# A change to a kernel

A Trainium2 kernel in raw Bass for eight cores. Each change is traced through the code before it is run; then its result is given, and at the end why.

## The inputs

The reference program's inputs, by name, type and shape, before any split over the cores:

~~~text
x: float32 [32, 128, 160]
ctx_2048: float32 [32, 128, 256]
L0_xattn_a1_wq: float32 [160, 1280]
L0_xattn_a1_wk: float32 [160, 1280]
L0_xattn_a1_wv: float32 [160, 1280]
L0_xattn_a1_wo: float32 [1280, 160]
L0_xattn_a1_bo: float32 [160]
L0_xattn_a2_wq: float32 [160, 1280]
L0_xattn_a2_wk: float32 [256, 1280]
L0_xattn_a2_wv: float32 [256, 1280]
L0_xattn_a2_wo: float32 [1280, 160]
L0_xattn_a2_bo: float32 [160]
L0_xattn_ff_w1: float32 [160, 1280]
L0_xattn_ff_b1: float32 [1280]
L0_xattn_ff_w2: float32 [640, 160]
L0_xattn_ff_b2: float32 [160]
L0_xattn_ln1_g: float32 [160]
L0_xattn_ln1_b: float32 [160]
L0_xattn_ln2_g: float32 [160]
L0_xattn_ln2_b: float32 [160]
L0_xattn_ln3_g: float32 [160]
L0_xattn_ln3_b: float32 [160]
L1_xattn_Wq: float32 [160, 160]
L1_xattn_Wk: float32 [160, 256]
L1_xattn_Wv: float32 [160, 256]
L1_xattn_Wk_ip: float32 [160, 256]
L1_xattn_Wv_ip: float32 [160, 256]
L1_xattn_Wo: float32 [160, 160]
L1_xattn_bo: float32 [160]
~~~

## The kernel

This version passes the check below. Parts that the changes do not touch are left out, as marked.

~~~python
from contextlib import ExitStack
import concourse.bass as bass
from concourse import mybir
F32 = mybir.dt.float32
F32R = mybir.dt.float32r
ACT = mybir.ActivationFunctionType
ALU = mybir.AluOpType
AX = mybir.AxisListType
CORES = 8
P = 128
B, N, C = 32 // CORES, 128, 160
T = B * N
CR = C - P
CTX = 256
KC = CTX // P
# ... lines 16 to 18 left out
FF = 4 * C
FT = FF // P
EPS = 1e-5
SCALE = float(DH) ** -0.5
VCH = 512
VCHUNKS = -(-INNER // VCH)
# ... lines 25 to 28 left out
QH = 32 // D1
Q1 = H1 // QH
W1 = B * Q1
SEGS = [(0, TEXT), (TEXT, N)]
GROUP_W = 2
OGROUPS = -(-Q1 // GROUP_W)
LAG_T, LAG_O = 3, 4
STEPS = PAIRS + LAG_O
UNITS = 2 * PAIRS
CTX_AT = 3
K_AHEAD = 2
V_LATE = {(0, 1): (0, 0), (0, 2): (0, 1), (0, 4): (1, 0), (0, 5): (1, 1), (0, 7): (2, 0), (0, 8): (2, 1), (1, 8): (2, 0), (1, 9): (2, 1)}
# ... lines 41 to 51 stand in the diff
def weight_chunks():
    order = [("k1", 0, 256), ("q1", 0, 256), ("v1", 0, 512), ("k1", 256, HALF), ("q1", 256, HALF), ("v1", 512, 1024),
             ("k1", HALF, INNER), ("q1", HALF, INNER), ("v1", 1024, INNER)]
    for name in ("k2", "v2", "q2", "w1"):
        order += [(name, 0, HALF), (name, HALF, INNER)]
# ... lines 57 to 62 left out
EARLY = 12
# ... lines 64 to 68 left out
CHUNKS_A_STEP = 2
# ... lines 70 to 72 left out
HT = T // 2
KEYS_AT = {(0, FT - 2): (2,), (0, FT - 1): (3,), (1, 0): (4,)}
# ... lines 75 to 92 left out
A_AT, B_AT = places(bank_tiles("q", "gate")), places(bank_tiles("k", "value"))
def v_slot(a, c):
    return (a + c) % 2
def build(nc, x_d, ctx_d, weights_d, rests_d, wo1, wo2, w2, b1_cols, rows, l1_kv, l1_wq, l1_wo, ident_d, mask_d, spread_d, out_d):
    es = ExitStack()
    with es:
        def sb(name, shape, dt=F32):
            return es.enter_context(nc.sbuf_tensor(name, shape, dt))
        def sem(name):
            return es.enter_context(nc.semaphore(name))
# ... lines 103 to 118 left out
        ident = sb("ident", [P, P])
        mask = sb("mask", [P, QH + 2 + Q1 * 32])
        spread = sb("spread", [P, OGROUPS, P])
# ... lines 122 to 124 left out
        head_mask, seg_mask, sum_cols = mask[:, 0:QH], mask[:, QH:QH + 2], mask[:, QH + 2:QH + 2 + Q1 * 32]
# ... lines 126 to 133 left out
        V = sb("V", [P, 2, B, VCH])
        prob = sb("prob", [P, 2, 2, T])
        pT = sb("pT", [P, 2, T])
        oT = sb("oT", [P, T])
# ... lines 138 to 140 left out
        nmx = sb("nmx", [P, 2, 2, B])
        den = sb("den", [P, 2, 2, B])
# ... lines 143 to 147 left out
        v_flat = V[:, :, :, :].rearrange("p a b n -> p (a b n)")
        hT = v_flat[:, 0:FT * T].rearrange("p (t n) -> p t n", t=FT)
        c_hi, c_lo = c_all[:, 0, :, :], c_all[:, 1, :, :]
        v_end = 2 * B * VCH
        gl = pT
        wo = [strA[:, :].rearrange("p (t n) -> p t n", n=C), strB[:, :].rearrange("p (t n) -> p t n", n=C)]
        kv_w0 = strA[:, FT * C:FT * C + 4 * C]
        kv_w = [t.rearrange("p (s n) -> p s n", s=2) for t in (kv_w0, kv_w1[:, :])]
        UNIT = Q1 * P
        kv_raw = [t[:, :, :].rearrange("p k n -> p (k n)")[:, UNIT:UNIT + 2 * C] for t in (qT, kT)]
        kv_raw += [v_flat[:, v_end - (i + 1) * 2 * C:v_end - i * 2 * C] for i in range(2)]
        assert max(B * VCH + UNIT, FT * T) <= v_end - 2 * 2 * C and UNIT + 2 * C <= 2 * T
        q_stack = [t.rearrange("p (g s d) -> p g s d", g=Q1, s=4) for t in
                   (strB[:, 2 * C:2 * C + UNIT], strB[:, 2 * C + UNIT:2 * C + 2 * UNIT], v_flat[:, B * VCH:B * VCH + UNIT],
                    staging[:, 2 * T:2 * T + UNIT])]
        k_stack = [t[:, :, :].rearrange("p k n -> p (k n)")[:, 0:UNIT].rearrange("p (g s d) -> p g s d", g=Q1, s=4)
                   for t in (qT, kT)]
        c_text, c_ip = (staging[:, i * KC * T:(i + 1) * KC * T].rearrange("p (k b n) -> p k b n", k=KC, b=B) for i in range(2))
        kT1 = staging[:, 2 * KC * T:2 * KC * T + W1 * N]
        wo3_at = 2 * KC * T + W1 * N
        wo3 = staging[:, wo3_at:wo3_at + OGROUPS * C].rearrange("p (k n) -> p k n", n=C)
        vx = [vz[:, i * H1 * 32:(i + 1) * H1 * 32] for i in range(2)]
        kbd = [split[name][i][:, k * T:(k + 1) * T] for name in ("k1", "v1") for i in range(2) for k in range(2)]
        qT1 = c_all[:, :, :, :].rearrange("p s k n -> p (s k) n")
        prob1 = prob[:, :, :, :].rearrange("p a h (q n) -> p (a h) q n", q=QH)
        wq_main = strB[:, 0:C]
        assert 2 * T + UNIT <= 2 * KC * T
# ... lines 175 to 196 stand in the diff
            sem(n) for n in ("ident_in", "ln1_in", "ln1_full", "rows_in", "const_in", "ctx_in", "wA_in", "wB_in", "kv1_in", "stored"))
        x_in = [sem(f"x_in{i}") for i in range(2)]
        stage_in = [sem(f"stage_in{i}") for i in range(SLOTS)]
        hi_done = [sem(f"hi_done{i}") for i in range(SLOTS)]
        lo_done = [sem(f"lo_done{i}") for i in range(SLOTS)]
        pool_const = sem("pool_const")
        stats_done, mv_ready, var_eps, rstd_ready, centred, scaled, ext_ready, nT_full, nhi_done, nlo_done, n_ready = (
            sem(n) for n in ("stats_done", "mv_ready", "var_eps", "rstd_ready", "centred", "scaled", "ext_ready", "nT_full",
                             "nhi_done", "nlo_done", "n_ready"))
        cT_full, chi_done, c_ready, cm_ready = (
            sem(n) for n in ("cT_full", "chi_done", "c_ready", "cm_ready"))
        a_full, b_full, a_done, b_done = (sem(n) for n in ("a_full", "b_full", "a_done", "b_done"))
        s_full, m_done, e_done, r_done, norm_done, t_full, t_done, o_full, o_done = (
            sem(n) for n in ("s_full", "m_done", "e_done", "r_done", "norm_done", "t_full", "t_done", "o_full", "o_done"))
        y_full, x_done, xb_ready = sem("y_full"), sem("x_done"), sem("xb_ready")
        xT_full, xT_done, khi_done, k_split, kT_full, kT1_done, kbd_done, v1_done = (
            sem(n) for n in ("xT_full", "xT_done", "khi_done", "k_split", "kT_full", "kT1_done", "kbd_done", "v1_done"))
        q_full, qhi_done, q_split, qT_full, qT1_done = (
            sem(n) for n in ("q_full", "qhi_done", "q_split", "qT_full", "qT1_done"))
# ... lines 216 to 221 stand in the diff
            name, part, c0, c1 = CHUNKS[i]
            k = i % SLOTS
            return staging[0:3 * CR if part == "rest" else P, k * HALF:k * HALF + c1 - c0]
        def hi_part(i):
            name, part, c0, c1 = CHUNKS[i]
# ... lines 227 to 237 left out
        def _(sp_eng):
# ... lines 239 to 258 left out
            sp_eng.dma_start(row[:, :, :], rows[2:10].unsqueeze(0).broadcast_to([P, 8, C])).then_inc(rows_in, 16)
            for i in range(LAYER_1, len(CHUNKS)):
                load(i)
                if i == CONST_AT:
                    sp_eng.dma_start(mask[:, :], mask_d).then_inc(const_in, 16)
                    sp_eng.dma_start(spread[:, :, :], spread_d).then_inc(const_in, 16)
# ... lines 265 to 269 left out
            sp_eng.dma_start(wo[0][:, 0:FT, :], w2.rearrange("(t p) n -> p t n", p=P)).then_inc(wA_in, 16)
# ... lines 271 to 273 left out
            sp_eng.dma_start(wo3, l1_wo.rearrange("k p n -> p k n")).then_inc(wo3_in, 16)
# ... lines 275 to 277 left out
            for b in range(B):
                sp_eng.wait_ge(x3_done, b + 1)
# ... lines 280 to 282 left out
        def _(pool):
# ... lines 284 to 297 left out
            def root(k):
                n, b0, b1 = PARTS[k]
                pool.wait_ge(mv_ready, B * n + b1)
                pool.tensor_tensor(rstd[:, 0, b0:b1], mv[:, b0:b1, 1], eps_t[:, b0:b1], ALU.add).then_inc(var_eps, 1)
                pool.wait_ge(var_eps, k + 1)
                pool.tensor_tensor(rstd[:, 1, b0:b1], rstd[:, 0, b0:b1], minus_half[:, b0:b1], ALU.pow).then_inc(rstd_ready, 1)
            def residual(f):
# ... lines 305 to 310 left out
                pool.tensor_tensor(xb[:, :, :], xc[:, :, :],
                                   row[:, 4 + f, :].unsqueeze(1).broadcast_to([P, B, C]), ALU.add).then_inc(xb_ready, 1)
            def normalise(u):
                for hh in range(2):
                    pool.wait_ge(r_done, 2 * u + hh + 1)
                    v = prob[:, u % 2, hh, :].rearrange("p (b n) -> p b n", b=B)
                    pool.tensor_tensor(v, v, rden[:, u % 2, hh, :].unsqueeze(2).broadcast_to([P, B, N]),
                                       ALU.mult).then_inc(norm_done, 1)
# ... lines 319 to 350 left out
            def key_halves(b):
                if b % 2 == 0:
                    pool.wait_ge(a_done, A_AT["kv", b] + 1)
                else:
                    pool.wait_ge(b_done, B_AT["kv", b] + 1)
                if b >= K_STACKS:
                    pool.wait_ge(kT_full, (Q1 * (b - K_STACKS + 1) - 1) // QGROUP + 1)
                k = kv_raw[b][:, 0:C].rearrange("p (g d) -> p g d", g=Q1).unsqueeze(2).broadcast_to([P, Q1, 2, 32])
                stack = k_stack[b % K_STACKS]
                pool.tensor_tensor(stack[:, :, 0:4:2, :].bitcast(F32R), k,
                                   zero.unsqueeze(2).unsqueeze(3).broadcast_to([P, Q1, 2, 32]), ALU.add).then_inc(khi_done, 1)
                pool.wait_ge(khi_done, b + 1)
                pool.tensor_tensor(stack[:, :, 1:4:2, :], k, stack[:, :, 0:4:2, :], ALU.subtract).then_inc(k_split, 1)
            def value_parts(b):
                pool.wait_ge(vx_zero, 1)
                if b >= 2:
                    pool.wait_ge(av1_full, Q1 * (b - 1))
                for first in range(GROUP_W):
                    count = len(range(first, Q1, GROUP_W))
                    v = kv_raw[b][:, C:2 * C].rearrange("p (g h d) -> p g h d", h=QH, d=D1)[:, first::GROUP_W]
                    for sg in range(2):
                        to = vx[b % 2].rearrange("p (g h r) -> p g h r", h=QH, r=32)[:, first::GROUP_W]
                        r0 = (2 * first + sg) * D1
                        last = pool.tensor_tensor(to[:, :, :, r0:r0 + D1], v,
                                                  seg_mask[:, sg:sg + 1].unsqueeze(2).unsqueeze(3).broadcast_to([P, count, QH, D1]),
                                                  ALU.mult)
                last.then_inc(v1_done, 1)
            def block_keys(w):
                pool.wait_ge(kT1_done, w // QGROUP + 1)
                if w >= KBD_SLOTS:
                    pool.wait_ge(s1_full, w - KBD_SLOTS + 1)
                pool.tensor_tensor(kbd[w % KBD_SLOTS].rearrange("p (h n) -> p h n", h=QH),
                                   kT1[:, w * N:(w + 1) * N].unsqueeze(1).broadcast_to([P, QH, N]),
                                   head_mask.unsqueeze(2).broadcast_to([P, QH, N]), ALU.mult).then_inc(kbd_done, 1)
# ... lines 385 to 390 left out
                key_halves(b)
            pool.wait_ge(const_in, 16 * 3)
            for w in range(KBD_SLOTS):
                block_keys(w)
                if w == 1:
# ... lines 396 to 405 stand in the diff
                act.wait_ge(stage_in[i % SLOTS], 16 * (i // SLOTS + 1))
                nc.scalar.activation(hi_part(i), slot(i), ACT.Copy).then_inc(hi_done[i % SLOTS], 1)
            def norm_halves(k):
                n, b0, b1 = PARTS[k]
                t = slice(b0 * N, b1 * N)
                act.wait_ge(nT_full, 2 * k + 1)
                nc.scalar.activation(n_hi[:, t], norm_banks[k][0][:, t], ACT.Copy).then_inc(nhi_done, 1)
                act.wait_ge(nT_full, 2 * k + 2)
                nc.scalar.activation(n_rest[0:3 * CR, t], norm_banks[k][1][0:3 * CR, t], ACT.Copy).then_inc(nhi_done, 1)
            def v_copy_a(a, c, j):
                n = min(VCH, INNER - c * VCH)
                act.wait_ge(a_full, A_AT["v", a, c, j] + 1)
                nc.scalar.activation(V[:, v_slot(a, c), 2 * j, 0:n], pA[:, 0:n], ACT.Copy).then_inc(a_done, 1)
            def q_copy(a, p):
                act.wait_ge(a_full, A_AT["q", a, p] + 1)
                if a * PAIRS + p >= 2:
                    act.wait_ge(s_full, 2 * (a * PAIRS + p - 1))
                nc.scalar.activation(qT[:, p % 2, :], pA[:, :], ACT.Copy, scale=SCALE).then_inc(a_done, 1)
            def t_copies(a, p):
                u = a * PAIRS + p
                for hh in range(2):
# ... lines 427 to 431 left out
                    nc.scalar.activation(pT[:, hh, :], pT_[:, :], ACT.Copy).then_inc(t_done, 1)
            def exps(a, p):
                u = a * PAIRS + p
                for hh in range(2):
# ... lines 436 to 438 left out
                    for b in range(B):
                        last = nc.scalar.activation(prob[:, u % 2, hh, b * N:(b + 1) * N], pS[hh][:, b * N:(b + 1) * N],
# ... lines 441 to 443 left out
            def kv_copy(b):
                if b % 2 == 0:
                    act.wait_ge(a_full, A_AT["kv", b] + 1)
                else:
                    act.wait_ge(b_full, B_AT["kv", b] + 1)
                bank = (pA, pB)[b % 2]
                nc.scalar.activation(kv_raw[b][:, 0:C], bank[:, 0:C], ACT.Copy, scale=SCALE1)
                nc.scalar.activation(kv_raw[b][:, C:2 * C], bank[:, C:2 * C],
                                     ACT.Copy).then_inc((a_done, b_done)[b % 2], 1)
            nc.scalar.dma_start(ident[:, :], ident_d).then_inc(ident_in, 16)
            nc.scalar.dma_start(ln1[:, :], rows[0:2].rearrange("r c -> (r c)").unsqueeze(0)).then_inc(ln1_in, 16)
# ... lines 455 to 463 left out
            for a in range(2):
                if a == 1:
                    for c, j in ((0, 0), (0, 1), (1, 0), (1, 1)):
# ... lines 467 to 469 left out
                        act.wait_ge(b_full, B_AT["v", 1, c, j] + 1)
                        nc.scalar.activation(V[:, v_slot(1, c), 2 * j + 1, :], pB[:, :], ACT.Copy).then_inc(b_done, 1)
                for s in range(STEPS):
# ... lines 473 to 477 left out
                    if a == 0 and s == CTX_AT:
                        for kc in range(KC):
                            act.wait_ge(cT_full, kc + 1)
                            nc.scalar.activation(c_hi[:, kc, :], pY[kc][:, :], ACT.Copy).then_inc(chi_done, 1)
# ... lines 482 to 487 left out
            def key_copy(j):
                act.wait_ge(kT_full, j + 1)
                nc.scalar.activation(kT1[:, j * T:(j + 1) * T], pS[j % 2][:, :], ACT.Copy).then_inc(kT1_done, 1)
            nc.scalar.activation(warm[:, 1:2], warm[:, 0:1], ACT.Gelu)
            def gate(h, t):
                k = h * FT + t
                act.wait_ge(a_full, A_AT["gate", h, t] + 1)
                if k == 0:
                    act.wait_ge(const_in, 16 * 3)
                if k >= 2:
                    act.wait_ge(b_done, B_AT["value", (k - 2) // FT, (k - 2) % FT] + 1)
                nc.scalar.activation(gl[:, k % 2, 0:HT], pA[:, 0:HT], ACT.Gelu, bias=b1c[:, FT + t:FT + t + 1]).then_inc(a_done, 1)
                for j in KEYS_AT.get((h, t), ()):
                    key_copy(j)
            def input_copies(i):
                act.wait_ge(xT_full, i + 1)
                t = slice(i * HT, (i + 1) * HT)
                nc.scalar.activation(xT[:, t], x_banks[i][:, 0:HT], ACT.Copy)
                nc.scalar.activation(xTr[:, t], x_banks[i][0:CR, HT:T], ACT.Copy).then_inc(xT_done, 1)
# ... lines 507 to 513 stand in the diff
                q = q_at[b].rearrange("p (g d) -> p g d", g=Q1).unsqueeze(2).broadcast_to([P, Q1, 2, 32])
                nc.scalar.activation(q_stack[b][:, :, 0:2, :].bitcast(F32R), q, ACT.Copy).then_inc(qhi_done, 1)
            for b in range(len(KV_AT), B):
                kv_copy(b)
            norm_halves(2)
            key_copy(0)
            for t in range(FT):
                gate(0, t)
# ... lines 522 to 524 left out
            for t in range(FT):
                gate(1, t)
                if t == 0:
                    input_copies(0)
                if t == 1:
                    for b in range(2):
                        query_high(b)
# ... lines 532 to 561 stand in the diff
                return nc.tensor.matmul(out, l, r, start=start, stop=stop, skip_group_check=True)
            waited = set()
            def weights_ready(name, cols):
                for i, (n, _, c0, c1) in enumerate(CHUNKS):
                    if n == name and c0 < cols.stop and cols.start < c1 and i not in waited:
                        waited.add(i)
                        pe.wait_ge(lo_done[i % SLOTS], i // SLOTS + 1)
            def terms(name, cols, toks, by_token):
                if name in ("k2", "v2"):
                    hi, lo = split[name]
                    pairs = [(w[:, kc, cols], c[:, kc, toks]) for kc in range(KC)
                             for w, c in ((hi, c_hi), (hi, c_lo), (lo, c_hi))]
                else:
                    hi, lo, rest = split[name]
                    pairs = [(hi[:, cols], n_hi[:, toks]), (lo[:, cols], n_hi[:, toks]), (hi[:, cols], n_lo[:, toks]),
                             (rest[:, cols], n_rest[0:3 * CR, toks])]
                return [(t, w) if by_token else (w, t) for w, t in pairs]
            def product(out, passes, norm):
                for i, (l, r) in enumerate(passes):
# ... lines 581 to 587 left out
                    last = mm(out, l, r, i == 0, i == len(passes) - 1)
                return last
            def into_a(i, name, cols, toks=slice(0, T), by_token=False, n=T, norm=None):
                weights_ready(name, cols)
                if i > 0:
                    pe.wait_ge(a_done, i)
                product(pA[:, 0:n], terms(name, cols, toks, by_token), norm).then_inc(a_full, 1)
            def into_b(i, name, cols, toks=slice(0, T), by_token=False, n=T, norm=None):
                weights_ready(name, cols)
                if i > 0:
                    pe.wait_ge(b_done, i)
                product(pB[:, 0:n], terms(name, cols, toks, by_token), norm).then_inc(b_full, 1)
# ... lines 600 to 627 left out
            def scores(a, p):
                u = a * PAIRS + p
                pe.wait_ge(a_done, A_AT["q", a, p] + 1)
                pe.wait_ge(b_done, B_AT["k", a, p] + 1)
# ... lines 632 to 640 left out
            def weigh(a, p):
# ... lines 642 to 645 left out
                pe.wait_ge(a_done, A_AT["v", a, p // 4, 1] + 1)
                pe.wait_ge(b_done, B_AT["v", a, p // 4, 1] + 1)
# ... lines 648 to 666 left out
            def keys_values(b, kc):
# ... lines 668 to 671 left out
                bank, done, full, at = (pA, a_done, a_full, A_AT) if b % 2 == 0 else (pB, b_done, b_full, B_AT)
                if kc == 0:
                    pe.wait_ge(done, at["kv", b])
# ... lines 675 to 678 left out
            def key_transposes(j):
# ... lines 680 to 683 left out
                pe.wait_ge(k_split, (QGROUP * j + QGROUP - 1) // Q1 + 1)
# ... lines 685 to 690 left out
            for i in range(WARM_UP):
                nc.tensor.transpose(pS0[:, 0:P], ident[:, :], ident[:, :])
                if i == ROW_AT:
                    pe.wait_ge(pool_const, 4)
                    pe.wait_ge(ln1_in, 16)
                    mm(pS1[:, 0:2 * C], ones[:, :], ln1[:, :], True, True).then_inc(ln1_full, 1)
# ... lines 697 to 741 left out
            def feed_forward(h, t):
                toks = slice(h * HT, (h + 1) * HT)
                if t < FT:
                    into_a(A_AT["gate", h, t], "w1", slice(FF + t * P, FF + (t + 1) * P), toks, n=HT,
                           norm=2 + h if t == 0 else None)
                    into_b(B_AT["value", h, t], "w1", slice(t * P, (t + 1) * P), toks, n=HT)
                for j in KEYS_AT.get((h, t), ()):
                    key_transposes(j)
                if t >= 1:
                    pe.wait_ge(b_done, B_AT["value", h, t - 1] + 1)
                    pe.wait_ge(n_ready, len(PARTS))
                    for b in range(2 * h, 2 * h + 2):
                        last = mm(yout(b), hT[:, t - 1, b * N:(b + 1) * N], wo[0][:, t - 1, :],
                                  t == 1 and b % 2 == 0, t == FT)
                    if t == FT:
# ... lines 757 to 764 stand in the diff
                    last = nc.tensor.transpose(x_banks[i][0:CR, (2 + k) * N:(3 + k) * N], xc[:, 2 * i + k, P:C], ident[:, :])
                last.then_inc(xT_full, 1)
            def queries(b):
                if b % 2 == 0:
                    pe.wait_ge(xT_done, b // 2 + 1)
                if b == 0:
                    pe.wait_ge(kT1_done, GROUPS)
                    pe.wait_ge(wB_in, 16 * 3)
                t = slice(b * N, (b + 1) * N)
                mm(q_at[b], xT[:, t], wq_main, b < 3, False)
# ... lines 775 to 783 stand in the diff
                    last = nc.tensor.transpose(qT_at[j][:, k * N:(k + 1) * N], q_stack[b][:, g, :, :].rearrange("p s d -> p (s d)"),
# ... lines 785 to 798 stand in the diff
            norm_transposes(2)
            key_transposes(0)
            for t in range(FT + 1):
                feed_forward(0, t)
# ... lines 803 to 805 left out
            for t in range(FT):
                feed_forward(1, t)
# ... lines 808 to 812 left out
                if t == 2:
                    query_transposes(0)
                if t == 3:
                    for w in range(2):
# ... lines 817 to 883 stand in the diff
                dve.wait_ge(hi_done[i % SLOTS], i // SLOTS + 1)
                lo, raw, hi = lo_operands(i)
                nc.vector.tensor_tensor(lo, raw, hi, ALU.subtract).then_inc(lo_done[i % SLOTS], 1)
            def high(i):
                dve.wait_ge(stage_in[i % SLOTS], 16 * (i // SLOTS + 1))
                if CHUNKS[i][0] == "w1" and CHUNKS[i - 1][0] != "w1":
                    dve.wait_ge(a_full, A_AT["q", 0, PAIRS - 1] + 1)
# ... lines 891 to 900 left out
            def norm_row(i):
                return pS1[:, i * C:(i + 1) * C] if i < 2 else row[:, i - 2, :]
            def norm_centre(k):
                n, b0, b1 = PARTS[k]
                for b in range(b0, b1):
                    dve.wait_ge(mv_ready, B * n + b + 1)
                    nc.vector.scalar_tensor_tensor(out=n_ext[:, b, 0:C], in0=xc[:, b, :], scalar=mv[:, b, 0:1],
                                                   in1=norm_row(2 * n), op0=ALU.subtract, op1=ALU.mult).then_inc(centred, 1)
            def norm_scale(k):
                n, b0, b1 = PARTS[k]
                dve.wait_ge(rstd_ready, k + 1)
                for b in range(b0, b1):
                    dve.wait_ge(centred, B * n + b + 1)
                    nc.vector.scalar_tensor_tensor(out=n_ext[:, b, 0:C], in0=n_ext[:, b, 0:C], scalar=rstd[:, 1, b:b + 1],
                                                   in1=norm_row(2 * n + 1), op0=ALU.mult, op1=ALU.add).then_inc(scaled, 1)
                    if b % 2 == 1:
                        dve.wait_ge(scaled, B * n + b + 1)
                        nc.vector.tensor_copy(n_ext[:, b - 1:b + 1, C:C + 2 * CR].rearrange("p b (s c) -> p b s c", s=2),
                                              n_ext[:, b - 1:b + 1, P:C].unsqueeze(2).broadcast_to([P, 2, 2, CR])).then_inc(
# ... lines 920 to 929 left out
            def v_copy_b(a, c, j):
                n = min(VCH, INNER - c * VCH)
                dve.wait_ge(b_full, B_AT["v", a, c, j] + 1)
                nc.vector.tensor_copy(V[:, v_slot(a, c), 2 * j + 1, 0:n], pB[:, 0:n]).then_inc(b_done, 1)
            def v_copies(a, c, j):
                n = min(VCH, INNER - c * VCH)
                dve.wait_ge(a_full, A_AT["v", a, c, j] + 1)
                nc.vector.tensor_copy(V[:, v_slot(a, c), 2 * j, 0:n], pA[:, 0:n]).then_inc(a_done, 1)
                v_copy_b(a, c, j)
            def k_copy(a, p):
                dve.wait_ge(b_full, B_AT["k", a, p] + 1)
                if a * PAIRS + p >= 2:
                    dve.wait_ge(s_full, 2 * (a * PAIRS + p - 1))
                nc.vector.tensor_copy(kT[:, p % 2, :], pB[:, :]).then_inc(b_done, 1)
# ... lines 944 to 949 left out
            def reciprocals(a, p):
                u = a * PAIRS + p
                for hh in range(2):
# ... lines 953 to 955 left out
                    nc.vector.reciprocal(rden[:, u % 2, hh, :], den[:, u % 2, hh, :]).then_inc(r_done, 1)
            def t_copy(a, p, hh):
# ... lines 958 to 961 left out
                nc.vector.tensor_copy(pT[:, hh, :], pT_[:, :]).then_inc(t_done, 1)
            def o_copy(a, p):
                dve.wait_ge(o_full, a * PAIRS + p + 1)
                nc.vector.tensor_copy(oT[:, :], pO[:, :]).then_inc(o_done, 1)
# ... lines 966 to 983 left out
            def split_chunks(s):
                first = EARLY + (s - 1) * CHUNKS_A_STEP
# ... lines 986 to 1029 left out
            def hidden(h, t):
                k = h * FT + t
                dve.wait_ge(b_full, B_AT["value", h, t] + 1)
                dve.wait_ge(a_done, A_AT["gate", h, t] + 1)
                nc.vector.scalar_tensor_tensor(out=hT[:, t, h * HT:(h + 1) * HT], in0=pB[:, 0:HT], scalar=b1c[:, t:t + 1],
                                               in1=gl[:, k % 2, 0:HT], op0=ALU.add, op1=ALU.mult).then_inc(b_done, 1)
            def query_lows(b):
                dve.wait_ge(qhi_done, 2 * (b // 2) + 2 if b >= 2 else b + 1)
# ... lines 1038 to 1074 stand in the diff
                nc.vector.tensor_tensor(xc[:, b, :], y1, xb[:, b, :], ALU.add).then_inc(x3_done, 1)
            dve.wait_ge(const_in, 16 * 3)
            for t in range(FT):
                hidden(0, t)
                if t == 0:
                    norm_lows(3)
            add_residual(2, [0])
            for t in range(FT):
                hidden(1, t)
# ... lines 1084 to 1107 stand in the diff
    from concourse.bass_utils import run_bass_kernel_spmd as run
    def f(name):
        return np.asarray(inputs[name])
    a = {"x": f("x"), "ctx": f("ctx_2048"), "wo1": f("L0_xattn_a1_wo"), "wo2": f("L0_xattn_a2_wo"), "w2": f("L0_xattn_ff_w2"),
         "b1_cols": f("L0_xattn_ff_b1").reshape(2 * FT, P).T}
# ... lines 1113 to 1121 left out
    kv = [np.concatenate([f(f"L1_xattn_Wk{s}").T, f(f"L1_xattn_Wv{s}").T], axis=1).reshape(KC, P, 2 * C) for s in ("", "_ip")]
    a["l1_kv"] = np.concatenate(kv, axis=2)
    a["l1_wq"] = f("L1_xattn_Wq").T
    heads_wo = f("L1_xattn_Wo").T.reshape(Q1, QH, D1, C)
    wo3 = np.zeros((OGROUPS, QH, GROUP_W, 2, D1, C), np.float32)
    for g in range(Q1):
        wo3[g // GROUP_W, :, g % GROUP_W] = heads_wo[g][:, None]
    a["l1_wo"] = wo3.reshape(OGROUPS, P, C)
    heads = np.arange(P)[:, None] % 32 // D1 == np.arange(QH)[None, :]
    text = np.arange(P)[:, None] < TEXT
    sums = np.zeros((P, Q1, 32), bool)
    sums[:, 0, 2 * Q1:] = True
    spread = np.zeros((QH, 32, OGROUPS, QH, GROUP_W, 2, D1), np.float32)
    for g in range(Q1):
        for sg in range(2):
            sums[:, g, 2 * g + sg] = (text if sg == 0 else ~text)[:, 0]
            for h in range(QH):
                spread[h, 2 * g + sg, g // GROUP_W, h, g % GROUP_W, sg] = 1.0
    a["mask"] = np.concatenate([heads, text, ~text, sums.reshape(P, Q1 * 32)], axis=1).astype(np.float32)
    a["spread"] = spread.reshape(P, OGROUPS, P)
# ... lines 1142 to 1155 left out
~~~

## The check

Each version is built for the chip and then run in the instruction-level simulator with its race detector on. The run must end, and the outputs must be finite and agree with the reference within bounds. A version can fail by a data race, a semaphore race, a deadlock, NaN or inf, wrong values, a read of memory that it has not written, or a refusal by the build. The simulator fills memory that was never written with NaN and refuses most reads of bytes that still belong to an earlier tile.

## Change 1, to the kernel above

~~~diff
--- before.py
+++ after.py
@@ -41,11 +41,12 @@
 FILL_AT = STEPS - 2
 KV_AT = {PAIRS + 2: 0, PAIRS + 3: 1}
 WARM_UP, ROW_AT = 24, 2
-LAG1_T, LAG1_V = 2, 4
+ROUNDS = W1 // 2
+LAG1_T, LAG1_V = 2, 3
+SPLIT_ROUNDS = tuple(r for r in range(ROUNDS) if (2 * r + 1) % Q1 == 0)
 QGROUP = VCH // P
 GROUPS = W1 // QGROUP
 KBD_SLOTS = 8
-QUERY_AT = {4: 2, 6: 3}
 K_STACKS = 2
 HALF = INNER // 2
 SLOTS = 8
@@ -175,22 +176,28 @@
         xT = staging[:, 0:T]
         xTr = staging[0:CR, T:2 * T]
         oT1 = v_flat[:, 0:2 * OGROUPS * N].rearrange("p (b k n) -> p b k n", b=2, k=OGROUPS)
-        rden1 = v_flat[:, 2 * OGROUPS * N:2 * OGROUPS * N + N]
-        o_raw = v_flat[:, 2 * OGROUPS * N + N:2 * OGROUPS * N + N + OGROUPS * N]
-        pA, pB, pS0, pS1, pT_, pO, pY0, pY1 = (es.enter_context(nc.psum_tensor(n, [P, 512], F32)) for n in
-                                               ("pA", "pB", "pS0", "pS1", "pT_", "pO", "pY0", "pY1"))
+        o_at, r_at = 2 * OGROUPS * N, 2 * OGROUPS * N + (OGROUPS + 1) * N
+        o_raw, sums_raw = v_flat[:, o_at:o_at + OGROUPS * N], v_flat[:, o_at + OGROUPS * N:r_at]
+        rden1, r1_raw = v_flat[:, r_at:r_at + N], v_flat[:, r_at + N:r_at + N + OGROUPS * N]
+        odd_at = B * VCH + UNIT
+        pT_pairs = [[pT[:, 0, :], pT[:, 1, :]], [oT[:, :], v_flat[:, odd_at:odd_at + T]]]
+        assert r_at + N + OGROUPS * N <= B * VCH and odd_at + T <= v_end - 2 * 2 * C
+        pAB, pS01 = (es.enter_context(nc.psum_tensor(n, [P, 1024], F32)) for n in ("pAB", "pS01"))
+        pA, pB, pS0, pS1 = (pair[:, i * 512:(i + 1) * 512] for pair in (pAB, pS01) for i in range(2))
+        pT_, pO, pY0, pY1 = (es.enter_context(nc.psum_tensor(n, [P, 512], F32)) for n in ("pT_", "pO", "pY0", "pY1"))
+        pairs = [pS01, pAB]
         pS = [pS0, pS1]
         pY = [pY0, pY1]
         norm_banks = [(pT_, pO)] * 3 + [(pY0, pY1)]
-        x_banks = [pT_, pA]
+        x_banks = [pT_, pY1]
         q_at = [pS0[:, 0:C], pS1[:, 0:C], pY1[:, 0:C], pY1[:, C:2 * C]]
         pT1 = [pT_, pY0]
-        qT_at = [pY0 if j < 2 else pB for j in range(GROUPS)]
-        y1 = pA[:, 0:C]
-        o1 = [bank[:, 0:OGROUPS * N] for bank in (pO, pY1)]
-        sums1 = [bank[:, OGROUPS * N:OGROUPS * N + N] for bank in (pO, pY1)]
-        r1 = pA[:, 0:OGROUPS * N]
+        qT_at = [pY0 if j < 2 else pY1 for j in range(GROUPS)]
+        y1 = pY1[:, 0:C]
+        o1, sums1 = pO[:, 0:OGROUPS * N], pO[:, OGROUPS * N:OGROUPS * N + N]
+        r1 = pY1[:, 0:OGROUPS * N]
         r1_last = [bank[:, 0:N] for bank in (pB, pT_, pY0)]
+        tops = [t[:, :, :, :].rearrange("p a h b -> p (a h b)").rearrange("p (s h) -> p s h", s=2) for t in (nmx, den)]
         def yout(b):
             return pY[b // 2][:, (b % 2) * C:(b % 2) * C + C]
         ident_in, ln1_in, ln1_full, rows_in, const_in, ctx_in, wA_in, wB_in, kv1_in, stored = (
@@ -216,6 +223,7 @@
         s1_full, mx1_done, sub1_done, e1_done, t1_full, t1_done, av1_full, r1_done, r1_full, o_copied, o1_done, vx_zero = (
             sem(n) for n in ("s1_full", "mx1_done", "sub1_done", "e1_done", "t1_full", "t1_done", "av1_full", "r1_done",
                              "r1_full", "o_copied", "o1_done", "vx_zero"))
+        r1_copied, last_done = sem("r1_copied"), sem("last_done")
         y1_full, x3_done, wo3_in = sem("y1_full"), sem("x3_done"), sem("wo3_in")
         block = es.enter_context(nc.Block())
         def slot(i):
@@ -396,10 +404,19 @@
                     value_parts(0)
             value_parts(1)
             residual(3)
+            def attended(b):
+                pool.wait_ge(r1_copied, b + 1)
+                if b >= 2:
+                    pool.wait_ge(y1_full, b - 1)
+                pool.tensor_tensor(oT1[:, b % 2, :, :].rearrange("p k n -> p (k n)"), o_raw, r1_raw, ALU.mult).then_inc(o1_done, 1)
             for w in range(KBD_SLOTS, W1):
                 block_keys(w)
-                if w in (Q1 + LAG1_V + KBD_SLOTS - 1, W1 - 1):
-                    value_parts(2 if w < W1 - 1 else 3)
+                if w == W1 - 5:
+                    value_parts(2)
+            attended(0)
+            value_parts(3)
+            for b in range(1, B - 1):
+                attended(b)
         @block.scalar
         def _(act):
             def high(i):
@@ -507,7 +524,7 @@
             def query_copy(j):
                 act.wait_ge(qT_full, j + 1)
                 if j >= 4:
-                    act.wait_ge(s1_full, QGROUP * (j - 3))
+                    act.wait_ge(s1_full, QGROUP)
                 nc.scalar.activation(qT1[:, j % 4, :], qT_at[j][:, :], ACT.Copy).then_inc(qT1_done, 1)
             def query_high(b):
                 act.wait_ge(q_full, b + 1)
@@ -532,30 +549,47 @@
                 if t == 2:
                     query_copy(0)
             nc.scalar.activation(warm[:, 1:2], warm[:, 0:1], ACT.Exp)
-            for s in range(W1 + LAG1_V + 2):
-                w = s - LAG1_T
-                if 0 <= w < W1:
+            def turned_copies(r):
+                for i in range(2):
+                    w = 2 * r + i
                     act.wait_ge(t1_full, w + 1)
-                    if w >= 2:
-                        act.wait_ge(av1_full, w - 1)
-                    nc.scalar.activation(pT[:, w % 2, :], pT1[w % 2][:, :], ACT.Copy).then_inc(t1_done, 1)
-                w = s
-                if w < W1:
-                    act.wait_ge(sub1_done, w + 1)
-                    nc.scalar.activation(prob1[:, w % 4, :, :], prob1[:, w % 4, :, :], ACT.Exp).then_inc(e1_done, 1)
-                if s == 1:
+                    if r >= 2:
+                        act.wait_ge(av1_full, w - 3)
+                    nc.scalar.activation(pT_pairs[r % 2][i], pT1[i][:, :], ACT.Copy).then_inc(t1_done, 1)
+            def window_exps(r):
+                act.wait_ge(sub1_done, r + 1)
+                both = prob1[:, 2 * (r % 2):2 * (r % 2) + 2, :, :]
+                nc.scalar.activation(both, both, ACT.Exp).then_inc(e1_done, 1)
+            def attended_copy(b):
+                act.wait_ge(av1_full, Q1 * (b + 1))
+                if b >= 1:
+                    act.wait_ge(o1_done, b)
+                if b < B - 1:
+                    nc.scalar.activation(v_flat[:, o_at:r_at], pO[:, :], ACT.Copy).then_inc(o_copied, 1)
+                else:
+                    act.wait_ge(r1_done, B)
+                    nc.scalar.activation(o_raw, o1, ACT.Copy).then_inc(o_copied, 1)
+            def spread_copy(b):
+                act.wait_ge(r1_full, b + 1)
+                nc.scalar.activation(r1_raw, r1, ACT.Copy).then_inc(r1_copied, 1)
+            query_copy(1)
+            for r in range(ROUNDS + LAG1_V):
+                if r == 1:
                     input_copies(1)
-                if s == 3:
+                if r in (5, 8, 10):
+                    attended_copy((5, 8, 10).index(r))
+                if 0 <= r - LAG1_T < ROUNDS:
+                    turned_copies(r - LAG1_T)
+                if r == 2:
                     for b in range(2, B):
                         query_high(b)
-                if s < W1 and s % QGROUP == 1 and s // QGROUP + 1 < GROUPS:
-                    query_copy(s // QGROUP + 1)
-                b, at = divmod(s - (Q1 - 1) - LAG1_V - 1, Q1)
-                if at == 0 and 0 <= b < B:
-                    act.wait_ge(r1_done, b + 1)
-                    if b >= 1:
-                        act.wait_ge(o1_done, b)
-                    nc.scalar.activation(o_raw, o1[b % 2], ACT.Copy).then_inc(o_copied, 1)
+                if r in (6, 9, 11):
+                    spread_copy((6, 9, 11).index(r))
+                if r < ROUNDS:
+                    window_exps(r)
+                if 3 <= r < 6:
+                    query_copy(r - 1)
+            attended_copy(B - 1)
         @block.tensor
         def _(pe):
             def mm(out, l, r, start, stop):
@@ -757,8 +791,6 @@
                         last.then_inc(y_full, 1)
             def input_transposes(i):
                 pe.wait_ge(x_done, 3 + i)
-                if i == 1:
-                    pe.wait_ge(a_done, len(A_AT))
                 for k in range(2):
                     nc.tensor.transpose(x_banks[i][:, k * N:(k + 1) * N], xc[:, 2 * i + k, 0:P], ident[:, :])
                 for k in range(2):
@@ -775,9 +807,7 @@
                 mm(q_at[b], xTr[:, t], rest1[:, :], False, b != 2).then_inc(q_full, 1)
             def query_transposes(j):
                 pe.wait_ge(q_split, (QGROUP * j + QGROUP - 1) // Q1 + 1)
-                if j == 2:
-                    pe.wait_ge(b_done, len(B_AT))
-                elif j > 0:
+                if j > 0:
                     pe.wait_ge(qT1_done, j)
                 for k in range(QGROUP):
                     b, g = divmod(QGROUP * j + k, Q1)
@@ -785,14 +815,67 @@
                                                ident[:, :])
                 last.then_inc(qT_full, 1)
             def window_scores(w):
+                r = w // 2
                 pe.wait_ge(kbd_done, w + 1)
                 pe.wait_ge(qT1_done, w // QGROUP + 1)
-                if w < 2:
+                if r == 0:
                     pe.wait_ge(q_split, w + 1)
+                elif r == 1:
+                    pe.wait_ge(a_done, len(A_AT))
+                    pe.wait_ge(b_done, len(B_AT))
                 else:
-                    pe.wait_ge(sub1_done, w - 1)
-                mm(pS[w % 2][:, :], qT1[:, w // QGROUP % 4, w % QGROUP * N:(w % QGROUP + 1) * N], kbd[w % KBD_SLOTS],
-                   True, True).then_inc(s1_full, 1)
+                    pe.wait_ge(sub1_done, r - 1)
+                mm(pairs[r % 2][:, w % 2 * 512:w % 2 * 512 + 512], qT1[:, w // QGROUP % 4, w % QGROUP * N:(w % QGROUP + 1) * N],
+                   kbd[w % KBD_SLOTS], True, True).then_inc(s1_full, 1)
+            def window_transposes(r):
+                pe.wait_ge(e1_done, r + 1)
+                for i in range(2):
+                    w = 2 * r + i
+                    if w == 1:
+                        pe.wait_ge(qT1_done, 2)
+                    if r >= 1:
+                        pe.wait_ge(t1_done, w - 1)
+                    for h in range(QH):
+                        last = nc.tensor.transpose(pT1[i][:, h * N:(h + 1) * N], prob1[:, w % 4, h, :], ident[:, :])
+                    last.then_inc(t1_full, 1)
+            def window_values(w):
+                b, g = divmod(w, Q1)
+                k, first = divmod(g, GROUP_W)
+                pe.wait_ge(t1_done, w + 1)
+                pe.wait_ge(v1_done, b + 1)
+                if g == 0 and b >= 1:
+                    pe.wait_ge(o_copied, b)
+                for h in range(QH):
+                    z = (g * QH + h) * 32
+                    mm(o1[32 * h:32 * h + 32, k * N:(k + 1) * N], vx[b % 2][:, z:z + 32],
+                       pT_pairs[w // 2 % 2][w % 2][:, h * N:(h + 1) * N], g == 0, first == GROUP_W - 1)
+                for h in range(QH):
+                    last = mm(sums1[32 * h:32 * h + 32, :], sum_cols[:, g * 32:g * 32 + 32],
+                              pT_pairs[w // 2 % 2][w % 2][:, h * N:(h + 1) * N], False, g == Q1 - 1)
+                last.then_inc(av1_full, 1)
+            def spread_sums(b):
+                pe.wait_ge(r1_done, b + 1)
+                if b >= 1:
+                    pe.wait_ge(x3_done, b)
+                else:
+                    pe.wait_ge(qT1_done, GROUPS)
+                for k in range(OGROUPS):
+                    if b == B - 1:
+                        mm(r1_last[k], spread[:, k, :], rden1, True, True).then_inc(r1_full, 1)
+                    else:
+                        last = mm(r1[:, k * N:(k + 1) * N], spread[:, k, :], rden1, True, True)
+                if b < B - 1:
+                    last.then_inc(r1_full, 1)
+            def y1_product(b):
+                if b == 0:
+                    pe.wait_ge(wo3_in, 16)
+                if b < B - 1:
+                    pe.wait_ge(o1_done, b + 1)
+                for k in range(OGROUPS):
+                    if b == B - 1:
+                        pe.wait_ge(last_done, k + 1)
+                    last = mm(y1, oT1[:, b % 2, k, :], wo3[:, k, :], k == 0, k == OGROUPS - 1)
+                last.then_inc(y1_full, 1)
             for b in range(len(KV_AT), B):
                 for kc in range(KC):
                     keys_values(b, kc)
@@ -817,67 +900,32 @@
                         window_scores(w)
                 if t == 4:
                     query_transposes(1)
-            for s in range(W1 + LAG1_V + 3):
-                if 2 <= s < W1:
-                    window_scores(s)
-                if 1 < s < W1 and s % QGROUP == 1 and s // QGROUP + 1 < GROUPS:
-                    query_transposes(s // QGROUP + 1)
-                if s == 0:
-                    feed_forward(1, FT)
-                if s == 2:
+            feed_forward(1, FT)
+            for r in range(1, ROUNDS + LAG1_V):
+                if r == 2:
                     input_transposes(1)
-                if s == 3:
+                if r < ROUNDS:
+                    for i in range(2):
+                        window_scores(2 * r + i)
+                if r - LAG1_V in SPLIT_ROUNDS:
+                    window_values(2 * (r - LAG1_V))
+                if 0 <= r - LAG1_T < ROUNDS:
+                    window_transposes(r - LAG1_T)
+                if r == 2:
                     for b in range(2, B):
                         queries(b)
-                w = s - LAG1_T
-                if 0 <= w < W1:
-                    pe.wait_ge(e1_done, w + 1)
-                    if w == 1:
-                        pe.wait_ge(qT1_done, 2)
-                    if w >= 2:
-                        pe.wait_ge(t1_done, w - 1)
-                    for h in range(QH):
-                        last = nc.tensor.transpose(pT1[w % 2][:, h * N:(h + 1) * N], prob1[:, w % 4, h, :], ident[:, :])
-                    last.then_inc(t1_full, 1)
-                w = s - LAG1_V
-                if 0 <= w < W1:
-                    b, g = divmod(w, Q1)
-                    k, first = divmod(g, GROUP_W)
-                    pe.wait_ge(t1_done, w + 1)
-                    pe.wait_ge(v1_done, b + 1)
-                    if g == 0:
-                        if b >= 2:
-                            pe.wait_ge(o1_done, b - 1)
-                        if b == 1:
-                            pe.wait_ge(q_split, B)
-                    for h in range(QH):
-                        z = (g * QH + h) * 32
-                        mm(o1[b % 2][32 * h:32 * h + 32, k * N:(k + 1) * N], vx[b % 2][:, z:z + 32],
-                           pT[:, w % 2, h * N:(h + 1) * N], g == 0, first == GROUP_W - 1)
-                    for h in range(QH):
-                        last = mm(sums1[b % 2][32 * h:32 * h + 32, :], sum_cols[:, g * 32:g * 32 + 32],
-                                  pT[:, w % 2, h * N:(h + 1) * N], False, g == Q1 - 1)
-                    last.then_inc(av1_full, 1)
-                b, at = divmod(s - (Q1 - 1) - LAG1_V - 1, Q1)
-                if at == 0 and 0 <= b < B:
-                    pe.wait_ge(r1_done, b + 1)
-                    if b >= 1:
-                        pe.wait_ge(x3_done, b)
-                    for k in range(OGROUPS):
-                        if b == B - 1:
-                            mm(r1_last[k], spread[:, k, :], rden1, True, True).then_inc(r1_full, 1)
-                        else:
-                            last = mm(r1[:, k * N:(k + 1) * N], spread[:, k, :], rden1, True, True)
-                    if b < B - 1:
-                        last.then_inc(r1_full, 1)
-                b, at = divmod(s - (Q1 - 1) - LAG1_V - 3, Q1)
-                if at == 0 and 0 <= b < B:
-                    if b == 0:
-                        pe.wait_ge(wo3_in, 16)
-                    for k in range(OGROUPS):
-                        pe.wait_ge(o1_done, b + 1 + (k if b == B - 1 else 0))
-                        last = mm(y1, oT1[:, b % 2, k, :], wo3[:, k, :], k == 0, k == OGROUPS - 1)
-                    last.then_inc(y1_full, 1)
+                if 3 <= r < 6:
+                    query_transposes(r - 1)
+                if r in (6, 9, 11):
+                    spread_sums((6, 9, 11).index(r))
+                if r in (7, 10):
+                    y1_product((7, 10).index(r))
+                if 0 <= r - LAG1_V < ROUNDS:
+                    for i in range(r - LAG1_V in SPLIT_ROUNDS, 2):
+                        window_values(2 * (r - LAG1_V) + i)
+            y1_product(B - 2)
+            spread_sums(B - 1)
+            y1_product(B - 1)
         @block.vector
         def _(dve):
             def low(i):
@@ -1038,37 +1086,34 @@
                 q = q_at[b].rearrange("p (g d) -> p g d", g=Q1).unsqueeze(2).broadcast_to([P, Q1, 2, 32])
                 stack = q_stack[b]
                 nc.vector.tensor_tensor(stack[:, :, 2:4, :], q, stack[:, :, 0:2, :], ALU.subtract).then_inc(q_split, 1)
-            def shift(w):
-                sc = pS[w % 2][:, :].rearrange("p (h n) -> p h n", h=QH)
-                top = nmx[:, w % 2, :, :]
-                dve.wait_ge(s1_full, w + 1)
+            def shift(r):
+                sc = pairs[r % 2][:, :].rearrange("p (h n) -> p h n", n=N)
+                to = prob1[:, 2 * (r % 2):2 * (r % 2) + 2, :, :].rearrange("p w h n -> p (w h) n")
+                top = tops[r % 2]
+                dve.wait_ge(s1_full, 2 * r + 2)
                 for sg, (s0, s1) in enumerate(SEGS):
                     nc.vector.tensor_reduce(top[:, sg, :], sc[:, :, s0:s1], AX.X, ALU.max, negate=True).then_inc(mx1_done, 1)
-                if w >= 4:
-                    dve.wait_ge(t1_full, w - 3)
+                if r >= 2:
+                    dve.wait_ge(t1_full, 2 * r - 2)
                 for sg, (s0, s1) in enumerate(SEGS):
-                    dve.wait_ge(mx1_done, 2 * w + sg + 1)
-                    last = nc.vector.tensor_tensor(prob1[:, w % 4, :, s0:s1], sc[:, :, s0:s1],
-                                                   top[:, sg, :].unsqueeze(2).broadcast_to([P, QH, s1 - s0]), ALU.add)
+                    dve.wait_ge(mx1_done, 2 * r + sg + 1)
+                    last = nc.vector.tensor_tensor(to[:, :, s0:s1], sc[:, :, s0:s1],
+                                                   top[:, sg, :].unsqueeze(2).broadcast_to([P, 2 * QH, s1 - s0]), ALU.add)
                 last.then_inc(sub1_done, 1)
             def sums_inverted(b):
-                dve.wait_ge(av1_full, Q1 * (b + 1))
+                if b < B - 1:
+                    dve.wait_ge(o_copied, b + 1)
+                else:
+                    dve.wait_ge(av1_full, W1)
                 if b >= 1:
                     dve.wait_ge(r1_full, b)
-                nc.vector.reciprocal(rden1, sums1[b % 2]).then_inc(r1_done, 1)
-            def attended(b):
-                dve.wait_ge(o_copied, b + 1)
-                if b >= 2:
-                    dve.wait_ge(y1_full, b - 1)
-                if b < B - 1:
-                    dve.wait_ge(r1_full, b + 1)
-                    nc.vector.tensor_tensor(oT1[:, b % 2, :, :].rearrange("p k n -> p (k n)"), o_raw, r1,
-                                            ALU.mult).then_inc(o1_done, 1)
-                else:
-                    for k in range(OGROUPS):
-                        dve.wait_ge(r1_full, b + 1 + k)
-                        nc.vector.tensor_tensor(oT1[:, b % 2, k, :], o_raw[:, k * N:(k + 1) * N], r1_last[k],
-                                                ALU.mult).then_inc(o1_done, 1)
+                nc.vector.reciprocal(rden1, sums_raw if b < B - 1 else sums1).then_inc(r1_done, 1)
+            def attended_last():
+                dve.wait_ge(o_copied, B)
+                for k in range(OGROUPS):
+                    dve.wait_ge(r1_full, B + k)
+                    nc.vector.tensor_tensor(oT1[:, (B - 1) % 2, k, :], o_raw[:, k * N:(k + 1) * N], r1_last[k],
+                                            ALU.mult).then_inc(last_done, 1)
             def result(b):
                 dve.wait_ge(xb_ready, 4)
                 dve.wait_ge(y1_full, b + 1)
@@ -1084,24 +1129,22 @@
                 if t == 1:
                     for b in range(2):
                         query_lows(b)
-                if t == 3:
-                    shift(0)
-            shift(1)
+            shift(0)
             add_residual(2, [1])
-            for s in range(W1 + LAG1_V + 4):
-                if 2 <= s < W1:
-                    shift(s)
-                if s in QUERY_AT:
-                    query_lows(QUERY_AT[s])
-                b, at = divmod(s - (Q1 - 1) - LAG1_V, Q1)
-                if at == 0 and 0 <= b < B:
-                    sums_inverted(b)
-                b, at = divmod(s - (Q1 - 1) - LAG1_V - 2, Q1)
-                if at == 0 and 0 <= b < B:
-                    attended(b)
-                b, at = divmod(s - (Q1 - 1) - LAG1_V - 4, Q1)
-                if at == 0 and 0 <= b < B:
-                    result(b)
+            for r in range(1, ROUNDS + LAG1_V):
+                if r < ROUNDS:
+                    shift(r)
+                if r == 2:
+                    for b in range(2, B):
+                        query_lows(b)
+                if r in (5, 8, 10):
+                    sums_inverted((5, 8, 10).index(r))
+                if r in (7, 10):
+                    result((7, 10).index(r))
+            result(B - 2)
+            sums_inverted(B - 1)
+            attended_last()
+            result(B - 1)
 def kernel(**inputs):
     import numpy as np
     import concourse.bacc as bacc
~~~

### Trace

1. The diff, hunk by hunk.
 - Constants: ROUNDS = W1 // 2, LAG1_V 4 to 3, SPLIT_ROUNDS added, QUERY_AT removed.
 - Buffers: sums_raw, r1_raw and pT_pairs laid in v_flat, pT and oT. pA/pB and pS0/pS1 become halves of pAB and pS01. x_banks[1], qT_at[2..4], y1 and r1 move to pY1; o1 and sums1 are pO only; tops are laid over nmx and den.
 - Semaphores: r1_copied and last_done added.
 - Pool: attended(b) added, value_parts(2) and (3) re-placed.
 - ACT: a loop over rounds; query_copy's slot wait becomes s1_full ≥ QGROUP.
 - PE: input_transposes(1) and query_transposes(2) lose the a_done and b_done waits; window_scores waits per round; the b==1 wait `pe.wait_ge(q_split, B)` goes away; new loop.
 - DVE: shift(r) covers two windows; reciprocal from sums_raw; attended_last; new loop.

2. Numbers. B=4, T=512, C=160. `kv_raw[...][:, 0:C]` split as (g, 32) gives Q1=5, and prob1 splits T into QH×N, so QH=4. W1=20, ROUNDS=10, OGROUPS=3, GROUPS=5, UNIT=640, v_end=4096. SPLIT_ROUNDS = (2, 7).

3. Space. PSUM: two tensors of 4 KiB and four of 2 KiB per partition make 8 banks, the whole 16 KiB. Each matmul output stays in one 512-column half. In v_flat: oT1 0:768, o_raw 768:1152, sums_raw 1152:1280, rden1 1280:1408, r1_raw 1408:1792, q_stack[2] 2048:2688, odd pT 2688:3200, kv_raw from 3456. They are disjoint and both sides of the assert hold. tops is [P, 2, 8] each, 16 columns as nmx and den have. Closed.

4. Is Pool's new operand set legal? `pool.tensor_tensor(oT1[...], o_raw, r1_raw, ALU.mult)` has SBUF operands only; the Trainium skill's PSUM page bars GpSimd from PSUM, and ACT makes the copies. r1_copied ≥ b+1 implies r1_full, r1_done and o_copied for b, so both inputs are written. attended(2) waits y1_full ≥ 1 before reusing slot 0. Closed.

5. Is o_raw, sums_raw or r1_raw overwritten early? attended_copy(b) waits o1_done ≥ b, which follows attended(b-1), which follows r1_done for b-1. spread_copy(b) comes later on ACT. Closed by `act.wait_ge(o1_done, b)`.

6. pO is single. Window 5 waits o_copied ≥ 1, from attended_copy(0), which waits av1_full ≥ 5; window 4 is issued ahead of it in round 5. Windows 10 and 15 wait 2 and 3. For b=3 DVE reads sums1 first; ACT copies o1 after r1_done ≥ 4, so the two never read pO together. g=0 carries start on every quadrant, and the sums columns then find clear bits. Closed.

7. Tail counts. o1_done totals 3 and y1_product(2) waits 3. last_done goes 1, 2, 3. r1_full is 3 after b=2 and then 4, 5, 6, as `B + k` asks. spread_sums(3) into pB, pT_ and pY0 follows av1_full = 20. Closed.

8. Deadlock? PE round 3 needs kbd_done 8, sub1_done 2 and e1_done 2, all produced by round 1 elsewhere. DVE shift(5) waits t1_full ≥ 8, which window_transposes(3) gives in PE round 5 after e1_done 4. Pool's value_parts(2) after block_keys(15) waits av1_full ≥ 5, met in round 5, and window 10 runs in round 8. attended(0) precedes value_parts(3), so y1_product(0) in round 7 is served. result(1) in DVE round 10 gets y1_full 2 from PE round 10. No cycle.

9. pT_pairs reuse: turned_copies(2) for w=4 waits av1_full ≥ 1 and w=5 waits 2, which are windows 0 and 1 of the same pair. shift(r) reuses prob1 after t1_full ≥ 2r-2, the end of round r-2. Closed.

10. pY1 has the most new users, in time order: yout(2), yout(3); x_banks[1]; q_at[2] at 0:160 and q_at[3] at 160:320; qT_at[2..4]; r1 and y1.
 - yout to x_banks[1]: input_transposes(1) waits x_done ≥ 4, after the residual add. Closed.
 - x_banks[1] to q_at[2]: queries(2) waits xT_done ≥ 2. Closed.
 - qT_at[4] to r1: spread_sums(0) waits qT1_done ≥ 5. Closed.
 - r1 to y1: y1_product(b) waits o1_done, after ACT's copy. y1 to r1: `pe.wait_ge(x3_done, b)`. Closed.

11. q_at[3] to qT_at[2]: are the readers of q_at[3] done before the transposes overwrite the bank? Its readers are query_high(3) on ACT and query_lows(3) on DVE. PE round 3 runs `query_transposes(r - 1)`, j=2, behind
 `pe.wait_ge(q_split, (QGROUP * j + QGROUP - 1) // Q1 + 1)`, which is 11 // 5 + 1 = 3, and `pe.wait_ge(qT1_done, 2)`.
 q_split gets one increment per query_lows. Value 3 means that query_lows(2) is complete; query_lows(3) brings it to 4. The ACT side closes: query_lows(2) waits `qhi_done` ≥ 4, so both query_high reads are done. The DVE side stays open.

12. Does another wait order query_lows(3) before that write? On DVE the order is shift(2), query_lows(2), query_lows(3), shift(3). Before query_transposes(2), PE in round 3 waits in window_scores(6), (7) for sub1_done ≥ 2 (shift(1)), kbd_done ≥ 8 and qT1_done ≥ 2, and in window_transposes(1) for e1_done ≥ 2 and t1_done ≥ 1, 2. All precede query_lows(3). Nothing reached through them comes from shift(3), and qT1_done ≥ 2 is query_copy(1).
 So PE may start writing pY1 when q_split becomes 3. Transpose k=1 writes columns 128:256 and k=2 writes 256:384, while query_lows(3) reads 160:320 as `q_at[3]`. The bytes overlap, and the bank and quadrants are the same. ACT gives t1_done 2 before the query_highs, so PE tends to stand at exactly this wait when query_lows(2) finishes and query_lows(3) starts.

13. Check of the removed lines. Before, qT_at[2] was pB, apart from q_at[3], and pY1's next writer for b=1 had `pe.wait_ge(q_split, B)`. That wait went with the move of o1 to pO, while the transposes moved into pY1. j=3 waits for 15 // 5 + 1 = 4, but comes a round too late.

14. queries(3) writing pY1 while query_high(2) reads q_at[2] after q_full ≥ 3 is also a same-bank pair, at disjoint columns. These lines are untouched, and the overlap in step 12 shares bytes, so the verdict does not rest on this pair.

15. Weighing. Space, deadlock and counts close. The missing order between query_transposes(2) on PE and query_lows(3) on DVE is absent on every schedule. The Trainium skill's PSUM page also makes such an overlap of engines in one bank and quadrant a collision. Wrong values in q_stack[3] would come only after that. The forecast is a data race on pY1 in round 3.

Verdict before the run: it fails with a data race (chance of passing: 4 in 100).

### Result

The version failed with a data race.

~~~text
PsumBankConflict: PSUM bank conflict (core 0): Activation READ(pY1) and the earlier PE WRITE(pY1) both use PSUM bank 7, partitions 0-31, and nothing orders them: the earlier instruction is PE instruction #1090 and engine Activation is only synchronized with PE instructions through #1089.
Prior Instruction I-2634 :  PE Matmult out=[dt.float32@pY1_set+160:[[512, 128], [1, 160]]] in=[dt.float32@strB_set:[[1600, 128], [1, 160]], dt.float32@staging_set+384:[[5120, 128], [1, 128]]] start_tensor_calc=False stop_tensor_calc=False tile_size=(128, 128) tile_position=(0, 0) 
Current Instruction I-982 : ACT Activation wait:S[q_full]>=3 out=[dt.float32r@V_set+2048:[[4096, 128], [128, 5], [1, 64]]] in=[dt.float32@pY1_set:[[512, 128], [32, 5], [0, 2], [1, 32]], 0, 1, 0] func=ActivationFunctionType.Copy  update:S[qhi_done]++1
~~~

## Trying a fix

Step 14 names the reported pair. The change lost its order by putting `window_transposes` before `queries`, so `t1_full` ≥ 2 no longer covers `queries(3)`; `query_high(2)` needs `q_full` 4. Steps 11 and 12's second hole needs `q_split` 4 before `query_transposes(2)`.

~~~diff
--- before.py
+++ after.py
@@ -528,5 +528,5 @@
                 nc.scalar.activation(qT1[:, j % 4, :], qT_at[j][:, :], ACT.Copy).then_inc(qT1_done, 1)
             def query_high(b):
-                act.wait_ge(q_full, b + 1)
+                act.wait_ge(q_full, B if b >= 2 else b + 1)
                 q = q_at[b].rearrange("p (g d) -> p g d", g=Q1).unsqueeze(2).broadcast_to([P, Q1, 2, 32])
                 nc.scalar.activation(q_stack[b][:, :, 0:2, :].bitcast(F32R), q, ACT.Copy).then_inc(qhi_done, 1)
@@ -807,5 +807,5 @@
                 mm(q_at[b], xTr[:, t], rest1[:, :], False, b != 2).then_inc(q_full, 1)
             def query_transposes(j):
-                pe.wait_ge(q_split, (QGROUP * j + QGROUP - 1) // Q1 + 1)
+                pe.wait_ge(q_split, B if j >= 2 else j + 1)
                 if j > 0:
                     pe.wait_ge(qT1_done, j)
~~~

`q_full` reaches 4 only after PE's last write of `q_at[3]`, and `q_split` reaches 4 only after the last read of it. PE issues `queries(3)` without waiting for either `query_high`, and `query_lows(3)` needs nothing from PE round 3, so no cycle appears. The waits for j=0 and j=1 stay 1 and 2. The remaining risk is another fault in the new rounds, behind left-out lines. Chance of passing: 80 in 100.

The patched version passed the check.

The pass confirms that the reported conflict is gone and that the two larger counts cause no deadlock; the patched version was not run on a chip. The patch cures the fault. It gives up the overlap of `query_high(2)` with `queries(3)`, which the shared bank forbids, and keeps the rounds. Moving `queries(2)` and `queries(3)` ahead of `window_transposes(0)` would also order the pair. No run tested the `q_split` hunk alone, so its need rests on the waits read in steps 11 to 13, not on a run.

## Why change 1 failed

Before the change, PE at s = 3 issued both late queries ahead of the transposes of window 1, and ACT waited for that window's `t1_full` count before `query_high(2)`. Matmuls complete in order, so both products were done.

The deciding rule is in the message and on the Trainium skill's PSUM page: two engines on one bank and quadrant collide even at disjoint columns, with wrong reads and status 1004. A chip would be harmed if the accesses overlap in time; not run.

The trace in hindsight. Right outcome, but by another pair than the reported one. Steps 11 to 13 decided it: `query_transposes(2)` against `query_lows(3)`. Their arithmetic holds, and the patched version closes that gap with `B if j >= 2 else j + 1` in `query_transposes`; no run shows that it races.

Step 14 had the reported pair, and "the verdict does not rest on this pair" set it aside. It noted untouched lines without checking that PE's `t1_full` increments had moved ahead of `queries`.

Step 15, "a data race on pY1 in round 3", is false for the reported failure: `queries(3)` stands in round 2.

The result settles step 14's doubt: two engines' unordered accesses to disjoint columns of one bank and quadrant conflict.

To carry over. When a loop is reordered, check for each pair of products sharing a PSUM bank and quadrant that the reader of one and the writer of the other, on different engines, are ordered one way or the other, since a later instruction's count may have been the only cover for an untouched wait.
